# A change to a kernel

A Trainium2 kernel in Tile. Each change is traced through the code before it is run; then its result is given, and at the end why.

## The inputs

From the reference program:

~~~python
kernel_name = 'mk_perceiver_d1_seqx_r2_68bc5c'
~~~

The reference program's inputs, by name, type and shape:

~~~text
x: float32 [8, 64, 512]
ctx_1024: float32 [8, 1601, 512]
L0_xattn_W: float32 [512, 512]
L0_xattn_b: float32 [512]
L0_attn_wq: float32 [512, 1024]
L0_attn_wk: float32 [512, 1024]
L0_attn_wv: float32 [512, 1024]
L0_attn_wo: float32 [1024, 512]
L0_attn_proj: float32 [64, 64]
L0_attn_w1: float32 [512, 2048]
L0_attn_b1: float32 [2048]
L0_attn_w2: float32 [2048, 512]
L0_attn_b2: float32 [512]
L0_attn_g1: float32 [512]
L0_attn_beta1: float32 [512]
L0_attn_g2: float32 [512]
L0_attn_beta2: float32 [512]
L0_ffn_w_router: float32 [512, 8]
L0_ffn_w0: float32 [8, 512, 1024]
L0_ffn_w1: float32 [8, 512, 1024]
L0_ffn_wo: float32 [8, 1024, 512]
~~~

## The kernel

This version passes the check below.

~~~python
from contextlib import ExitStack
import concourse.bass as bass
import concourse.tile as tile
from concourse import mybir
from concourse.masks import make_identity
from concourse._compat import with_exitstack
F32 = mybir.dt.float32
AF = mybir.ActivationFunctionType
ALU = mybir.AluOpType
AX = mybir.AxisListType
P = 128
B, S, D = 8, 64, 512
LK = 1601
NT = B * S // P
KC = D // P
GK = 512
NG = LK // GK
TAIL = LK - NG * GK
H, DH = 16, 64
FF = 2048
NE, FE = 8, 1024
LN_EPS = 1e-5
RING = 13
AHEAD = 6
@with_exitstack
def perceiver_kernel(
    ctx: ExitStack,
    tc: tile.TileContext,
    x: bass.AP,
    context: bass.AP,
    xw: bass.AP,
    xb: bass.AP,
    wq: bass.AP,
    wk: bass.AP,
    wv: bass.AP,
    wo: bass.AP,
    proj: bass.AP,
    w1: bass.AP,
    b1: bass.AP,
    w2: bass.AP,
    b2: bass.AP,
    g1: bass.AP,
    beta1: bass.AP,
    g2: bass.AP,
    beta2: bass.AP,
    w_router: bass.AP,
    e_w0: bass.AP,
    e_w1: bass.AP,
    e_wo: bass.AP,
    out: bass.AP,
):
    nc = tc.nc
    const = ctx.enter_context(tc.tile_pool(name="const", bufs=1))
    resid = ctx.enter_context(tc.tile_pool(name="resid", bufs=1))
    ring = ctx.enter_context(tc.tile_pool(name="ring", bufs=RING))
    tails = ctx.enter_context(tc.tile_pool(name="tails", bufs=4))
    small = ctx.enter_context(tc.tile_pool(name="small", bufs=2))
    ps = ctx.enter_context(tc.tile_pool(name="ps", bufs=4, space=bass.MemoryType.PSUM))
    dram = ctx.enter_context(tc.tile_pool(name="dram", bufs=1, space=bass.MemoryType.DRAM))
    mn_dram = dram.tile([B * S, D], F32, name="mn_dram")
    def mm_bank(name):
        return ps.tile([P, 512], F32, tag="mm", name=name)
    def acc_bank(name):
        return ps.tile([P, 512], F32, tag="acc", name=name)
    xs = resid.tile([P, NT, D], F32, name="xs")
    x_rows = x.rearrange("(t two) s d -> t (two s) d", two=2)
    for t in range(NT):
        nc.sync.dma_start(xs[:, t, :], x_rows[t])
    streamed, order, issued = {}, [], [0]
    def stream(key, src):
        order.append((key, src))
    for t in range(NT):
        for g in range(NG):
            for h in range(2):
                src = context[2 * t + h, g * GK : (g + 1) * GK, :]
                stream(("ctx", t, g, h), src.rearrange("(p c) d -> p c d", c=GK // P))
        for h in range(2):
            stream(("tail", t, h), context[2 * t + h, NG * GK : LK, :])
    def by_rows(w, r):
        return w[r * 512 : (r + 1) * 512, :].rearrange("(c p) n -> p c n", p=P)
    def by_cols(w, n):
        return w[:, n * 512 : (n + 1) * 512].rearrange("(c p) n -> p c n", p=P)
    for n in range(2):
        stream(("wv", n), by_cols(wv, n))
    for n in range(2):
        stream(("wq", n), by_cols(wq, n))
        stream(("wk", n), by_cols(wk, n))
    for r in range(2):
        stream(("wo", r), by_rows(wo, r))
    for n in range(FF // 512):
        stream(("w1", n), by_cols(w1, n))
        stream(("w2", n), by_rows(w2, n))
    for e in range(NE):
        for n in range(FE // 512):
            stream(("e_w0", e, n), by_cols(e_w0[e], n))
            stream(("e_w1", e, n), by_cols(e_w1[e], n))
            stream(("e_wo", e, n), by_rows(e_wo[e], n))
    place = {key: i for i, (key, _) in enumerate(order)}
    def issue_to(n):
        while issued[0] < min(n, len(order)):
            key, src = order[issued[0]]
            name = "_".join(str(k) for k in key)
            if key[0] == "tail":
                t_ = tails.tile([P, D], F32, tag="tail", name=name)
                nc.sync.dma_start(t_[:TAIL, :], src)
            else:
                t_ = ring.tile([P, 4, 512], F32, tag="ring", name=name)
                nc.sync.dma_start(t_, src)
            streamed[key] = t_
            issued[0] += 1
    def need(*key):
        issue_to(place[key] + 1 + AHEAD)
        return streamed[key]
    ident = const.tile([P, P], F32, name="ident")
    make_identity(nc, ident)
    eps = const.tile([P, 1], F32, name="eps")
    nc.gpsimd.memset(eps, LN_EPS)
    xb_bc = const.tile([P, D], F32, name="xb_bc")
    nc.gpsimd.dma_start(xb_bc, xb.partition_broadcast(P))
    b2_bc = const.tile([P, D], F32, name="b2_bc")
    nc.gpsimd.dma_start(b2_bc, b2.partition_broadcast(P))
    def columns(v, n, name):
        c = const.tile([P, n], F32, name=name)
        nc.gpsimd.dma_start(c, v.rearrange("(c p) -> p c", p=P))
        return c
    g1_c = columns(g1, KC, "g1_c")
    beta1_c = columns(beta1, KC, "beta1_c")
    g2_c = columns(g2, KC, "g2_c")
    beta2_c = columns(beta2, KC, "beta2_c")
    b1_c = columns(b1, FF // P, "b1_c")
    router = const.tile([P, KC, NE], F32, name="router")
    nc.gpsimd.dma_start(router, w_router.rearrange("(c p) e -> p c e", p=P))
    proj2 = const.tile([P, P], F32, name="proj2")
    nc.gpsimd.memset(proj2, 0.0)
    for r in range(2):
        nc.gpsimd.dma_start(proj2[r * DH : (r + 1) * DH, r * DH : (r + 1) * DH], proj)
    mask = const.tile([P, P], F32, name="mask")
    nc.gpsimd.memset(mask, 1.0)
    nc.gpsimd.affine_select(
        out=mask,
        in_=mask,
        compare_op=ALU.is_ge,
        fill=0.0,
        base=0,
        pattern=[[1, P]],
        channel_multiplier=-1,
    )
    nc.gpsimd.memset(mask[0:S, S:P], 0.0)
    enum = const.tile([P, NE], F32, name="enum")
    for e in range(NE):
        nc.gpsimd.memset(enum[:, e : e + 1], float(e - NE))
    ones = const.tile([P, P], F32, name="ones")
    nc.gpsimd.memset(ones, 1.0)
    earlier = const.tile([P, P], F32, name="earlier")
    nc.gpsimd.affine_select(
        out=earlier,
        in_=ones,
        compare_op=ALU.is_gt,
        fill=0.0,
        base=0,
        pattern=[[1, P]],
        channel_multiplier=-1,
    )
    slot = const.tile([P, B * S], F32, name="slot")
    nc.gpsimd.iota(
        slot, pattern=[[1, B * S]], base=1, channel_multiplier=0, allow_small_or_imprecise_dtypes=True
    )
    token = const.tile([P, NT], F32, name="token")
    nc.gpsimd.iota(
        token, pattern=[[P, NT]], base=1, channel_multiplier=1, allow_small_or_imprecise_dtypes=True
    )
    spare = const.tile([P, 1], F32, name="spare")
    nc.gpsimd.iota(
        spare, pattern=[[0, 1]], base=B * S, channel_multiplier=1, allow_small_or_imprecise_dtypes=True
    )
    zero = const.tile([P, D], F32, name="zero")
    nc.gpsimd.memset(zero, 0.0)
    nc.gpsimd.dma_start(out[B * S :, :], zero)
    turn = [0]
    def evacuate(dst, src):
        turn[0] += 1
        if turn[0] % 2:
            nc.vector.tensor_copy(dst, src)
        else:
            nc.scalar.copy(dst, src)
    def layernorm(dst, src, name):
        mv = small.tile([P, NT, 2], F32, tag="mv", name=f"mv_{name}")
        for t in range(NT):
            st = small.tile([P, 6], F32, tag="st", name=f"st_{name}_{t}")
            nc.vector.bn_stats(st, src[:, t, :])
            nc.vector.bn_aggr(mv[:, t, :], st)
        std = small.tile([P, NT], F32, tag="std", name=f"std_{name}")
        nc.scalar.activation(std, mv[:, :, 1], AF.Sqrt, bias=eps)
        rstd = small.tile([P, NT], F32, tag="rstd", name=f"rstd_{name}")
        nc.vector.reciprocal(rstd, std)
        for t in range(NT):
            nc.vector.tensor_scalar(
                dst[:, t, :], src[:, t, :], mv[:, t, 0:1], rstd[:, t : t + 1], ALU.subtract, ALU.mult
            )
    def transposed(dst, src, name, scale=None, shift=None):
        for c in range(KC):
            bank = mm_bank(f"tr_{name}_{c}")
            for t in range(NT):
                nc.tensor.transpose(bank[:, t * P : (t + 1) * P], src[:, t, c * P : (c + 1) * P], ident)
            if scale is None:
                evacuate(dst[:, c, :], bank)
            else:
                nc.vector.tensor_scalar(
                    dst[:, c, :], bank, scale[:, c : c + 1], shift[:, c : c + 1], ALU.mult, ALU.add
                )
    with (
        tc.tile_pool(name="xa", bufs=1) as xa,
        tc.tile_pool(name="xa2", bufs=2) as xa2,
    ):
        w_sb = xa.tile([P, KC, D], F32, tag="w", name="w_sb")
        nc.sync.dma_start(w_sb, xw.rearrange("(c p) h -> p c h", p=P))
        issue_to(AHEAD)
        pn = xa.tile([P, NT, D], F32, tag="pn", name="pn")
        layernorm(pn, xs, "p")
        pb = xa.tile([P, NT], F32, name="pb")
        for t in range(NT):
            prod = xa2.tile([P, D], F32, tag="tmp", name=f"pb_{t}")
            nc.vector.scalar_tensor_tensor(
                prod, pn[:, t, :], 1.0, xb_bc, ALU.mult, ALU.mult, accum_out=pb[:, t : t + 1]
            )
        p_t = xa.tile([P, KC, B * S], F32, tag="pT", name="p_t")
        transposed(p_t, pn, "p")
        pw_t = xa.tile([P, KC, B * S], F32, tag="pn", name="pw_t")
        for hc in range(KC):
            bank = mm_bank(f"pw_{hc}")
            for oc in range(KC):
                nc.tensor.matmul(
                    bank,
                    w_sb[:, oc, hc * P : (hc + 1) * P],
                    p_t[:, oc, :],
                    start=(oc == 0),
                    stop=(oc == KC - 1),
                )
            evacuate(pw_t[:, hc, :], bank)
        w_t = xa.tile([P, KC, D], F32, tag="pT", name="w_t")
        transposed(w_t, w_sb, "w")
        def key_group(t, g, scores):
            width = GK if g < NG else TAIL
            sc = acc_bank(f"sc_{t}_{g}")
            for h in range(2):
                ct = xa2.tile([P, KC, GK], F32, tag="ctxT", name=f"ctxT_{t}_{g}_{h}")
                keys = need("ctx", t, g, h) if g < NG else need("tail", t, h)
                for c in range(KC):
                    bank = mm_bank(f"ct_{t}_{g}_{h}_{c}")
                    if g < NG:
                        for j in range(GK // P):
                            nc.tensor.transpose(
                                bank[:, j * P : (j + 1) * P], keys[:, j, c * P : (c + 1) * P], ident
                            )
                    else:
                        nc.tensor.transpose(
                            bank[:, :TAIL], keys[:TAIL, c * P : (c + 1) * P], ident[:TAIL, :TAIL]
                        )
                    evacuate(ct[:, c, :width], bank[:, :width])
                for c in range(KC):
                    nc.tensor.matmul(
                        sc[h * S : (h + 1) * S, :width],
                        pw_t[:, c, (2 * t + h) * S : (2 * t + h + 1) * S],
                        ct[:, c, :width],
                        start=(c == 0),
                        stop=(c == KC - 1),
                    )
            nc.scalar.activation(
                scores[:, g * GK : g * GK + width], sc[:, :width], AF.Identity, bias=pb[:, t : t + 1]
            )
        def attend(t, scores):
            negmax = small.tile([P, 1], F32, tag="negmax", name=f"negmax_{t}")
            nc.vector.tensor_reduce(negmax, scores, AX.X, ALU.max, negate=True)
            rowsum = small.tile([P, 1], F32, tag="rowsum", name=f"rowsum_{t}")
            nc.scalar.activation(scores, scores, AF.Exp, bias=negmax, accum_out=rowsum)
            rinv = small.tile([P, 1], F32, tag="rinv", name=f"rinv_{t}")
            nc.vector.reciprocal(rinv, rowsum)
            yield
            e_t = xa.tile([P, 4 * NG + 1, P], F32, tag="w", name=f"eT_{t}")
            for g in range(NG + 1):
                bank = mm_bank(f"et_{t}_{g}")
                if g < NG:
                    for j in range(4):
                        k = g * GK + j * P
                        nc.tensor.transpose(bank[:, j * P : (j + 1) * P], scores[:, k : k + P], ident)
                    evacuate(e_t[:, 4 * g : 4 * g + 4, :].rearrange("p j q -> p (j q)"), bank)
                else:
                    nc.tensor.transpose(bank[:TAIL, :P], scores[:, NG * GK : LK], ident)
                    evacuate(e_t[:TAIL, 4 * NG, :], bank[:TAIL, :P])
            av = acc_bank(f"av_{t}")
            for h in range(2):
                for g in range(NG):
                    for j in range(4):
                        nc.tensor.matmul(
                            av[h * S : (h + 1) * S, :],
                            e_t[:, 4 * g + j, h * S : (h + 1) * S],
                            streamed["ctx", t, g, h][:, j, :],
                            start=(g == 0 and j == 0),
                            stop=False,
                        )
                nc.tensor.matmul(
                    av[h * S : (h + 1) * S, :],
                    e_t[:TAIL, 4 * NG, h * S : (h + 1) * S],
                    streamed["tail", t, h][:TAIL, :],
                    start=False,
                    stop=True,
                )
            av_sb = xa2.tile([P, D], F32, tag="tmp", name=f"av_sb_{t}")
            nc.vector.tensor_scalar(av_sb, av, rinv, None, ALU.mult)
            bank = mm_bank(f"avt_{t}")
            for c in range(KC):
                nc.tensor.transpose(bank[:, c * P : (c + 1) * P], av_sb[:, c * P : (c + 1) * P], ident)
            av_t = xa2.tile([P, KC, P], F32, tag="avT", name=f"avT_{t}")
            evacuate(av_t.rearrange("p c q -> p (c q)"), bank)
            o = acc_bank(f"xo_{t}")
            for c in range(KC):
                nc.tensor.matmul(o, av_t[:, c, :], w_t[:, c, :], start=(c == 0), stop=(c == KC - 1))
            o_sb = xa2.tile([P, D], F32, tag="tmp", name=f"o_sb_{t}")
            nc.vector.tensor_tensor(o_sb, o, xb_bc, ALU.add)
            nc.vector.scalar_tensor_tensor(xs[:, t, :], o_sb, 0.0, xs[:, t, :], ALU.max, ALU.add)
            yield
        attending = None
        for t in range(NT):
            scores = xa2.tile([P, LK], F32, tag="scores", name=f"scores_{t}")
            for g in range(NG + 1):
                key_group(t, g, scores)
                if g == 0 and attending is not None:
                    next(attending)
            attending = attend(t, scores)
            next(attending)
        next(attending)
    xin = resid.tile([P, NT, D], F32, name="xin")
    with (
        tc.tile_pool(name="la", bufs=1) as la,
        tc.tile_pool(name="la2", bufs=2) as la2,
    ):
        layernorm(xin, xs, "xin")
        hn = la.tile([P, NT, D], F32, tag="aT", name="hn")
        layernorm(hn, xin, "h")
        h_t = la.tile([P, KC, B * S], F32, tag="hT", name="h_t")
        transposed(h_t, hn, "h", g1_c, beta1_c)
        v_sb = la.tile([P, NT, H, DH + 1], F32, tag="v", name="v_sb")
        nc.gpsimd.memset(v_sb[:, :, :, DH : DH + 1].rearrange("p t h o -> p (t h o)"), 1.0)
        for n in range(2):
            wv_n = need("wv", n)
            for t in range(NT):
                bank = mm_bank(f"v_{n}_{t}")
                for c in range(KC):
                    nc.tensor.matmul(
                        bank,
                        h_t[:, c, t * P : (t + 1) * P],
                        wv_n[:, c, :],
                        start=(c == 0),
                        stop=(c == KC - 1),
                    )
                evacuate(
                    v_sb[:, t, n * 8 : (n + 1) * 8, 0:DH], bank.rearrange("p (h e) -> p h e", e=DH)
                )
        a_t = la.tile([P, H * DH // P, B * S], F32, tag="aT", name="a_t")
        def features(j, which):
            w = need(which, j // 4)
            bank = mm_bank(f"{which}_{j}")
            for c in range(KC):
                nc.tensor.matmul(
                    bank,
                    w[:, c, (j % 4) * P : (j % 4 + 1) * P],
                    h_t[:, c, :],
                    start=(c == 0),
                    stop=(c == KC - 1),
                )
            lin = la2.tile([P, B * S], F32, tag="lin", name=f"lin_{which}_{j}")
            nc.scalar.copy(lin, bank)
            pr = acc_bank(f"pr_{which}_{j}")
            nc.tensor.matmul(pr, proj2, lin, start=True, stop=True)
            ex = la2.tile([P, B * S], F32, tag="ex", name=f"ex_{which}_{j}")
            nc.vector.tensor_scalar_min(ex, pr, 0.0)
            nc.scalar.activation(ex, ex, AF.Exp)
            phi = la2.tile([P, B * S], F32, tag=f"phi_{which}", name=f"phi_{which}_{j}")
            nc.vector.scalar_tensor_tensor(phi, pr, 0.0, ex, ALU.max, ALU.add)
            return phi
        def heads(j, q, k):
            at = la2.tile([P, NT, P], F32, tag="at", name=f"at_{j}")
            masked = []
            for r in range(2):
                rows = slice(r * DH, (r + 1) * DH)
                bank = mm_bank(f"qk_{j}_{r}")
                for t in range(NT):
                    cols = slice(t * P, (t + 1) * P)
                    nc.tensor.matmul(bank[:, cols], k[rows, cols], q[rows, cols], start=True, stop=True)
                m = la2.tile([P, NT, P], F32, tag="masked", name=f"masked_{j}_{r}")
                nc.vector.tensor_tensor(
                    m,
                    bank.rearrange("p (t q) -> p t q", t=NT),
                    mask[:, None, :].to_broadcast([P, NT, P]),
                    ALU.mult,
                )
                masked.append(m)
            for r in range(2):
                bank = acc_bank(f"num_{j}_{r}")
                num = bank[:, : NT * (DH + 1)].rearrange("p (t e) -> p t e", t=NT)
                for t in range(NT):
                    nc.tensor.matmul(
                        num[:, t, :], masked[r][:, t, :], v_sb[:, t, 2 * j + r, :], start=True, stop=True
                    )
                den = small.tile([P, NT], F32, tag="den", name=f"den_{j}_{r}")
                nc.vector.tensor_scalar_add(den, num[:, :, DH], 1e-6)
                rden = small.tile([P, NT], F32, tag="rden", name=f"rden_{j}_{r}")
                nc.vector.reciprocal(rden, den)
                nc.vector.tensor_tensor(
                    at[:, :, r * DH : (r + 1) * DH],
                    num[:, :, 0:DH],
                    rden[:, :, None].to_broadcast([P, NT, DH]),
                    ALU.mult,
                )
            bank = mm_bank(f"att_{j}")
            for t in range(NT):
                nc.tensor.transpose(bank[:, t * P : (t + 1) * P], at[:, t, :], ident)
            evacuate(a_t[:, j, :], bank)
        before = None
        for j in range(H // 2):
            qk = (features(j, "wq"), features(j, "wk"))
            if before is not None:
                heads(*before)
            before = (j, *qk)
        heads(*before)
        wo_r = [need("wo", r) for r in range(2)]
        nchunk = H * DH // P
        for t in range(NT):
            o = acc_bank(f"wo_{t}")
            for c in range(nchunk):
                nc.tensor.matmul(
                    o,
                    a_t[:, c, t * P : (t + 1) * P],
                    wo_r[c // 4][:, c % 4, :],
                    start=(c == 0),
                    stop=(c == nchunk - 1),
                )
            nc.vector.tensor_tensor(xin[:, t, :], o, xin[:, t, :], ALU.add)
        h2n = la.tile([P, NT, D], F32, tag="aT", name="h2n")
        layernorm(h2n, xin, "h2")
        h2_t = la.tile([P, KC, B * S], F32, tag="hT", name="h2_t")
        transposed(h2_t, h2n, "h2", g2_c, beta2_c)
        for t in range(NT):
            nc.gpsimd.tensor_tensor(xin[:, t, :], xin[:, t, :], b2_bc, ALU.add)
            nc.gpsimd.tensor_tensor(xs[:, t, :], xs[:, t, :], xin[:, t, :], ALU.add)
        acc = [acc_bank(f"mlp_{t}") for t in range(NT)]
        def mlp_out(f, hid):
            w = need("w2", f // 4)
            for t in range(NT):
                nc.tensor.matmul(
                    acc[t],
                    hid[:, t * P : (t + 1) * P],
                    w[:, f % 4, :],
                    start=(f == 0),
                    stop=(f == FF // P - 1),
                )
        before = None
        for f in range(FF // P):
            w = need("w1", f // 4)
            bank = mm_bank(f"hid_{f}")
            for c in range(KC):
                nc.tensor.matmul(
                    bank,
                    w[:, c, (f % 4) * P : (f % 4 + 1) * P],
                    h2_t[:, c, :],
                    start=(c == 0),
                    stop=(c == KC - 1),
                )
            hid = la2.tile([P, B * S], F32, tag="lin", name=f"hid_sb_{f}")
            nc.scalar.activation(hid, bank, AF.Gelu, bias=b1_c[:, f : f + 1])
            if before is not None:
                mlp_out(*before)
            before = (f, hid)
        mlp_out(*before)
        for t in range(NT):
            nc.vector.tensor_tensor(xs[:, t, :], acc[t], xs[:, t, :], ALU.add)
    with (
        tc.tile_pool(name="moe", bufs=1) as moe,
        tc.tile_pool(name="moe2", bufs=2) as moe2,
    ):
        mn = moe.tile([P, NT, D], F32, name="mn")
        layernorm(mn, xs, "m")
        for t in range(NT):
            nc.sync.dma_start(mn_dram[t * P : (t + 1) * P, :], mn[:, t, :])
            nc.sync.dma_start(out[t * P : (t + 1) * P, :], xs[:, t, :])
        m_t = moe.tile([P, KC, B * S], F32, name="m_t")
        transposed(m_t, mn, "m")
        bank = mm_bank("router")
        for t in range(NT):
            for c in range(KC):
                nc.tensor.matmul(
                    bank[:, t * NE : (t + 1) * NE],
                    m_t[:, c, t * P : (t + 1) * P],
                    router[:, c, :],
                    start=(c == 0),
                    stop=(c == KC - 1),
                )
        logits = moe.tile([P, NT, NE], F32, name="logits")
        nc.vector.tensor_copy(logits.rearrange("p t e -> p (t e)"), bank[:, : NT * NE])
        full = [P, NT, NE]
        enum_bc = enum[:, None, :].to_broadcast(full)
        def largest(values, name):
            top = moe.tile([P, NT], F32, name=f"top_{name}")
            nc.vector.tensor_reduce(top, values, AX.X, ALU.max)
            which = moe.tile(full, F32, name=f"which_{name}")
            nc.vector.tensor_tensor(which, values, top[:, :, None].to_broadcast(full), ALU.is_equal)
            nc.vector.tensor_tensor(which, which, enum_bc, ALU.mult)
            first = moe.tile([P, NT], F32, name=f"first_{name}")
            nc.vector.tensor_reduce(first, which, AX.X, ALU.min)
            onehot = moe.tile(full, F32, name=f"onehot_{name}")
            nc.vector.tensor_tensor(onehot, enum_bc, first[:, :, None].to_broadcast(full), ALU.is_equal)
            return top, onehot
        top1, hot1 = largest(logits, "1")
        rest = moe.tile(full, F32, name="rest")
        nc.vector.scalar_tensor_tensor(rest, hot1, -3.0e38, logits, ALU.mult, ALU.add)
        top2, hot2 = largest(rest, "2")
        e2 = moe.tile([P, NT], F32, name="e2")
        nc.vector.tensor_tensor(e2, top2, top1, ALU.subtract)
        nc.scalar.activation(e2, e2, AF.Exp)
        r1 = moe.tile([P, NT], F32, name="r1")
        nc.vector.tensor_scalar_add(r1, e2, 1.0)
        nc.vector.reciprocal(r1, r1)
        nc.vector.tensor_tensor(e2, e2, r1, ALU.mult)
        gating = moe.tile(full, F32, name="gating")
        nc.vector.tensor_tensor(gating, hot1, r1[:, :, None].to_broadcast(full), ALU.mult)
        hot2g = moe.tile(full, F32, name="hot2g")
        nc.vector.tensor_tensor(hot2g, hot2, e2[:, :, None].to_broadcast(full), ALU.mult)
        nc.vector.tensor_tensor(gating, gating, hot2g, ALU.add)
        member = moe.tile(full, F32, name="member")
        nc.vector.tensor_tensor(member, hot1, hot2, ALU.add)
        bank = mm_bank("ranks")
        for t in range(1, NT):
            nc.tensor.matmul(
                bank[:, t * NE : NT * NE],
                ones,
                member[:, 0 : NT - t, :].rearrange("p t e -> p (t e)"),
                start=(t == 1),
                stop=False,
                skip_group_check=True,
            )
        nc.tensor.matmul(
            bank[:, : NT * NE],
            earlier,
            member.rearrange("p t e -> p (t e)"),
            start=False,
            stop=True,
            skip_group_check=True,
        )
        rank = moe.tile(full, F32, name="rank")
        flat = "p t e -> p (t e)"
        nc.vector.scalar_tensor_tensor(
            rank.rearrange(flat), bank[:, : NT * NE], 1.0, member.rearrange(flat), ALU.add, ALU.mult
        )
        bank2 = mm_bank("counts")
        for t in range(NT):
            nc.tensor.matmul(
                bank2[:, :NE], ones, member[:, t, :], start=(t == 0), stop=(t == NT - 1)
            )
        counts = moe.tile([P, NE], mybir.dt.int32, name="counts")
        nc.vector.tensor_copy(counts, bank2[:, :NE])
        info = moe.tile([P, NT, NE, 2], F32, name="info")
        nc.vector.tensor_copy(info[:, :, :, 0], token[:, :, None].to_broadcast(full))
        nc.vector.tensor_copy(info[:, :, :, 1], gating)
        _, n_of = nc.values_load_multi_w_load_instructions(
            counts[0:1, :],
            min_val=0,
            max_val=B * S,
            skip_runtime_bounds_check_because="a count of the tokens' one-hot rows, at most one per token",
        )
        def gather(e, i):
            nm, tag = f"{e}_{i}", "0" if i == 0 else "more"
            held = NE if i == 0 else 2
            onehot = moe2.tile([P, NT, P], F32, tag="onehot", name=f"onehot_{nm}")
            nc.vector.tensor_tensor(
                onehot,
                slot[:, i * P : (i + 1) * P][:, None, :].to_broadcast([P, NT, P]),
                rank[:, :, e : e + 1].to_broadcast([P, NT, P]),
                ALU.is_equal,
            )
            bank = mm_bank(f"who_{nm}")
            for t in range(NT):
                nc.tensor.matmul(
                    bank[:, 0:2], onehot[:, t, :], info[:, t, e, :], start=(t == 0), stop=(t == NT - 1)
                )
            who = moe2.tile([P, 2], F32, tag=f"who{tag}", bufs=held, name=f"who_{nm}")
            nc.vector.tensor_copy(who, bank[:, 0:2])
            src = moe2.tile([P, 1], mybir.dt.uint32, tag="src", name=f"src_{nm}")
            nc.vector.tensor_scalar(src, who[:, 0:1], 1.0, 0.0, ALU.subtract, ALU.max)
            none = moe2.tile([P, 1], F32, tag="none", name=f"none_{nm}")
            nc.vector.tensor_scalar(none, who[:, 0:1], 0.0, None, ALU.is_equal)
            dst = moe2.tile([P, 1], mybir.dt.uint32, tag=f"dst{tag}", bufs=held, name=f"dst_{nm}")
            nc.vector.scalar_tensor_tensor(dst, none, spare, src, ALU.mult, ALU.add)
            xg = moe2.tile([P, D], F32, tag=f"xg{tag}", bufs=held, name=f"xg_{nm}")
            nc.gpsimd.indirect_dma_start(
                out=xg,
                out_offset=None,
                in_=mn_dram,
                in_offset=bass.IndirectOffsetOnAxis(ap=src[:, 0:1], axis=0),
                bounds_check=B * S - 1,
                oob_is_err=True,
            )
            return xg, who, dst
        def expert_tile(e, i, xg, who, dst):
            nm = f"{e}_{i}"
            bank = mm_bank(f"xgt_{nm}")
            for c in range(KC):
                nc.tensor.transpose(bank[:, c * P : (c + 1) * P], xg[:, c * P : (c + 1) * P], ident)
            xg_t = moe2.tile([P, KC, P], F32, tag="xgT", name=f"xgT_{nm}")
            evacuate(xg_t.rearrange("p c q -> p (c q)"), bank)
            hids = []
            for n in range(FE // 512):
                banks = []
                for which in ("e_w0", "e_w1"):
                    w = need(which, e, n)
                    bank = mm_bank(f"{which}_{nm}_{n}")
                    for c in range(KC):
                        nc.tensor.matmul(
                            bank, xg_t[:, c, :], w[:, c, :], start=(c == 0), stop=(c == KC - 1)
                        )
                    banks.append(bank)
                act = moe2.tile([P, 512], F32, tag="act", name=f"act_{nm}_{n}")
                nc.scalar.activation(act, banks[0], AF.Silu)
                hid = moe2.tile([P, 512], F32, tag="mid", name=f"mid_{nm}_{n}")
                nc.vector.tensor_tensor(hid, banks[1], act, ALU.mult)
                hids.append(hid)
            y = acc_bank(f"y_{nm}")
            for n in range(FE // 512):
                bank = mm_bank(f"ht_{nm}_{n}")
                for c in range(4):
                    nc.tensor.transpose(
                        bank[:, c * P : (c + 1) * P], hids[n][:, c * P : (c + 1) * P], ident
                    )
                h_t = moe2.tile([P, 4, P], F32, tag="hidT", name=f"hidT_{nm}_{n}")
                evacuate(h_t.rearrange("p c q -> p (c q)"), bank)
                w = need("e_wo", e, n)
                for c in range(4):
                    nc.tensor.matmul(
                        y,
                        h_t[:, c, :],
                        w[:, c, :],
                        start=(n == 0 and c == 0),
                        stop=(n == FE // 512 - 1 and c == 3),
                    )
            y_sb = moe2.tile([P, D], F32, tag="y", name=f"y_sb_{nm}")
            nc.scalar.activation(y_sb, y, AF.Copy, scale=who[:, 1:2])
            nc.gpsimd.indirect_dma_start(
                out=out,
                out_offset=bass.IndirectOffsetOnAxis(ap=dst[:, 0:1], axis=0),
                in_=y_sb,
                in_offset=None,
                bounds_check=B * S + P - 1,
                oob_is_err=True,
                compute_op=ALU.add,
            )
        first = [gather(e, 0) for e in range(NE)]
        for e in range(NE):
            expert_tile(e, 0, *first[e])
            with tc.If(n_of[e] > P):
                expert_tile(e, 1, *gather(e, 1))
                with tc.If(n_of[e] > 2 * P):
                    expert_tile(e, 2, *gather(e, 2))
                    with tc.If(n_of[e] > 3 * P):
                        expert_tile(e, 3, *gather(e, 3))
_INS = [
    "x",
    "ctx_1024",
    "L0_xattn_W",
    "L0_xattn_b",
    "L0_attn_wq",
    "L0_attn_wk",
    "L0_attn_wv",
    "L0_attn_wo",
    "L0_attn_proj",
    "L0_attn_w1",
    "L0_attn_b1",
    "L0_attn_w2",
    "L0_attn_b2",
    "L0_attn_g1",
    "L0_attn_beta1",
    "L0_attn_g2",
    "L0_attn_beta2",
    "L0_ffn_w_router",
    "L0_ffn_w0",
    "L0_ffn_w1",
    "L0_ffn_wo",
]
_OUTS = [((B * S + P, D), "float32")]
def kernel(**inputs):
    import numpy as _np
    import concourse.bacc as _bacc
    import concourse.tile as _tile
    from concourse import mybir as _mybir
    from concourse.bass_utils import run_bass_kernel_spmd as _run
    nc = _bacc.Bacc("TRN2", target_bir_lowering=False, num_devices=1)
    arrays, args = {}, []
    for name in _INS:
        a = _np.ascontiguousarray(inputs[name])
        arrays[f"in_{name}_dram"] = a
        args.append(
            nc.dram_tensor(f"in_{name}_dram", a.shape, _mybir.dt.from_np(a.dtype), kind="ExternalInput").ap()
        )
    for i, (shape, dtype) in enumerate(_OUTS):
        dt = _mybir.dt.from_np(_np.dtype(dtype))
        args.append(nc.dram_tensor(f"out_{i}_dram", shape, dt, kind="ExternalOutput").ap())
    with _tile.TileContext(nc) as tc:
        perceiver_kernel(tc, *args)
    r = _run(nc, [arrays], core_ids=[0])
    return r.results[0]["out_0_dram"][: B * S].reshape(B, S, D)
~~~

## The check

Each version is built for the chip and then run in the instruction-level simulator with its race detector on. The run must end, and the outputs must be finite and agree with the reference within bounds. A version can fail by a data race, a semaphore race, a deadlock, NaN or inf, wrong values, a read of memory that it has not written, or a refusal by the build. The simulator fills memory that was never written with NaN and refuses most reads of bytes that still belong to an earlier tile. Tile gives a tile its slot at its first write; tiles of one tag take their slots in the order in which the code first writes them, while other ready work may be reordered; a deadlock over slots is found when the kernel is built.

## Change 1, to the kernel above

~~~diff
--- before.py
+++ after.py
@@ -600,47 +600,52 @@
                 oob_is_err=True,
             )
             return xg, who, dst
-        def expert_tile(e, i, xg, who, dst):
-            nm = f"{e}_{i}"
+        def turned(nm, xg):
             bank = mm_bank(f"xgt_{nm}")
             for c in range(KC):
                 nc.tensor.transpose(bank[:, c * P : (c + 1) * P], xg[:, c * P : (c + 1) * P], ident)
             xg_t = moe2.tile([P, KC, P], F32, tag="xgT", name=f"xgT_{nm}")
             evacuate(xg_t.rearrange("p c q -> p (c q)"), bank)
-            hids = []
-            for n in range(FE // 512):
-                banks = []
-                for which in ("e_w0", "e_w1"):
-                    w = need(which, e, n)
-                    bank = mm_bank(f"{which}_{nm}_{n}")
-                    for c in range(KC):
-                        nc.tensor.matmul(
-                            bank, xg_t[:, c, :], w[:, c, :], start=(c == 0), stop=(c == KC - 1)
-                        )
-                    banks.append(bank)
+            return xg_t
+        def expert_tile(e, i, xg_t, who, dst, after=None):
+            nm = f"{e}_{i}"
+            def up(which, n):
+                w = need(which, e, n)
+                bank = mm_bank(f"{which}_{nm}_{n}")
+                for c in range(KC):
+                    nc.tensor.matmul(
+                        bank, xg_t[:, c, :], w[:, c, :], start=(c == 0), stop=(c == KC - 1)
+                    )
+                return bank
+            def gated(n, bank0, bank1):
                 act = moe2.tile([P, 512], F32, tag="act", name=f"act_{nm}_{n}")
-                nc.scalar.activation(act, banks[0], AF.Silu)
+                nc.scalar.activation(act, bank0, AF.Silu)
                 hid = moe2.tile([P, 512], F32, tag="mid", name=f"mid_{nm}_{n}")
-                nc.vector.tensor_tensor(hid, banks[1], act, ALU.mult)
-                hids.append(hid)
-            y = acc_bank(f"y_{nm}")
-            for n in range(FE // 512):
+                nc.vector.tensor_tensor(hid, bank1, act, ALU.mult)
+                return hid
+            def hidden_t(n, hid):
                 bank = mm_bank(f"ht_{nm}_{n}")
                 for c in range(4):
-                    nc.tensor.transpose(
-                        bank[:, c * P : (c + 1) * P], hids[n][:, c * P : (c + 1) * P], ident
-                    )
+                    nc.tensor.transpose(bank[:, c * P : (c + 1) * P], hid[:, c * P : (c + 1) * P], ident)
                 h_t = moe2.tile([P, 4, P], F32, tag="hidT", name=f"hidT_{nm}_{n}")
                 evacuate(h_t.rearrange("p c q -> p (c q)"), bank)
+                return h_t
+            def down(n, h_t, cs):
                 w = need("e_wo", e, n)
-                for c in range(4):
+                for c in cs:
                     nc.tensor.matmul(
-                        y,
-                        h_t[:, c, :],
-                        w[:, c, :],
-                        start=(n == 0 and c == 0),
-                        stop=(n == FE // 512 - 1 and c == 3),
+                        y, h_t[:, c, :], w[:, c, :], start=(n == 0 and c == 0), stop=(n == 1 and c == 3)
                     )
+            hid0 = gated(0, up("e_w0", 0), up("e_w1", 0))
+            bank0 = up("e_w0", 1)
+            h_t0 = hidden_t(0, hid0)
+            hid1 = gated(1, bank0, up("e_w1", 1))
+            y = acc_bank(f"y_{nm}")
+            down(0, h_t0, range(3))
+            h_t1 = hidden_t(1, hid1)
+            down(0, h_t0, [3])
+            said = after() if after is not None else None
+            down(1, h_t1, range(4))
             y_sb = moe2.tile([P, D], F32, tag="y", name=f"y_sb_{nm}")
             nc.scalar.activation(y_sb, y, AF.Copy, scale=who[:, 1:2])
             nc.gpsimd.indirect_dma_start(
@@ -652,15 +657,23 @@
                 oob_is_err=True,
                 compute_op=ALU.add,
             )
-        first = [gather(e, 0) for e in range(NE)]
-        for e in range(NE):
-            expert_tile(e, 0, *first[e])
-            with tc.If(n_of[e] > P):
-                expert_tile(e, 1, *gather(e, 1))
-                with tc.If(n_of[e] > 2 * P):
-                    expert_tile(e, 2, *gather(e, 2))
-                    with tc.If(n_of[e] > 3 * P):
-                        expert_tile(e, 3, *gather(e, 3))
+            return said
+        def overflow(e, i):
+            xg, who, dst = gather(e, i)
+            expert_tile(e, i, turned(f"{e}_{i}", xg), who, dst)
+        with tc.manual_schedule(engines={mybir.EngineType.PE}):
+            first = [gather(e, 0) for e in range(NE)]
+            xg_t = turned("0_0", first[0][0])
+            for e in range(NE):
+                def following(e=e):
+                    return turned(f"{e + 1}_0", first[e + 1][0]) if e + 1 < NE else None
+                xg_t = expert_tile(e, 0, xg_t, *first[e][1:], after=following)
+                with tc.If(n_of[e] > P):
+                    overflow(e, 1)
+                    with tc.If(n_of[e] > 2 * P):
+                        overflow(e, 2)
+                        with tc.If(n_of[e] > 3 * P):
+                            overflow(e, 3)
 _INS = [
     "x",
     "ctx_1024",
~~~

### Trace

1. Hunks in order, without judgement.
- Hunk 1a: `turned(nm, xg)` is split out. It takes a `mm` bank, makes four transposes and one `xgT` tile, and returns that tile.
- Hunk 1b: `expert_tile` now receives `xg_t`. It contains `up`, `gated`, `hidden_t` and `down`, using tags `mm`, `act`, `mid`, `hidT`, `acc` and the ring weights.
- Hunk 1c: the new order is up 0/0, up 1/0, up 0/1, transposes of hid0, up 1/1, three down matmuls, transposes of hid1, the fourth down matmul, `after()`, then four down matmuls.
- Hunk 2a: it returns `said`, and adds `overflow(e, i)`.
- Hunk 2b: `tc.manual_schedule(engines={mybir.EngineType.PE})` wraps the gathers and the expert loop. The next expert's `turned` is made inside the current expert.

2. Names and arguments. `first[e]` is `(xg, who, dst)`, so `*first[e][1:]` supplies `who, dst`. The call becomes `expert_tile(e, 0, xg_t, who, dst, after=following)`. `following(e=e)` binds e at definition. At e=0 it turns `first[1][0]` under the name `1_0`; at e=6 it turns `first[7][0]`; at e=7 it gives None, and no later trip uses it. `overflow` passes no `after`, so `said` is None and is dropped. `y` is read in `down` as a closure variable; `y = acc_bank(f"y_{nm}")` stands before `down(0, h_t0, range(3))`. Every name exists before its read.

3. Is the accumulation into `y` still one whole group? The order is (n,c) = (0,0),(0,1),(0,2), then hid1's transposes, (0,3), possibly the next `turned`, then (1,0) to (1,3). `start` is true only at (0,0) and `stop` only at (1,3), with FE//512 = 2. All eight products appear once. The intervening transposes go to `mm` banks, and each [P,512] fp32 tile fills one 2 KiB bank. The Trainium skill's PSUM page says a first matmul clears bits only in its own bank's written quadrants, so those transposes cannot clear the bits of `y`. The sum is the former one.

4. Can four `mm` slots deadlock with the PE in written order? For a tile, the first writes are e_w0_0 (slot a), e_w1_0 (b), e_w0_1 (c), ht_0 (d), e_w1_1, ht_1, xgt of the next.
- ht_0 reads hid0, which needs the Silu of a and the product with b. Both producers precede ht_0 on the PE, and neither reader needs a later PE instruction.
- The fifth bank, e_w1_1, needs a free slot. Bank a was freed by the Silu, which must already have run for ht_0 to start.
- ht_1 needs hid1, made from c and e_w1_1. Slot b was freed by hid0's product.
- The next xgt can take d after `evacuate` into hidT, or c or e_w1_1's slot after hid1.
Every wait points backward, so no cycle forms here.

5. The eight gathers come first: each uses one `who` bank, released by `tensor_copy(who, bank[:, 0:2])`. The fifth waits only for that copy from the first. `onehot` has two buffers, each freed by its four matmuls. Tags `who0`, `dst0` and `xg0` have eight buffers for eight live sets. Then `turned("0_0", ...)` waits for an indirect load, itself waiting on `src` and `mn_dram`, all earlier work.

6. Does `xgT` with two buffers hold? `moe2` has `bufs=2`. At expert 0, xgT_0_0 occupies one slot and is last read by `up("e_w1", 1)`. xgT_1_0 is first written in `after()`, later on the PE, in the other slot. If an overflow runs, xgT_0_1 needs a slot while xgT_1_0 stays live until expert 1. Slot 0_0 is released, so it fits.
Then xgT_0_2: would it have to take the slot of 1_0 by strict rotation? Slots come from a free pool, so it takes the one xgT_0_1 gave up after its last `up`. The same applies to 0_3. When expert 1 writes 2_0, xgT_1_0 has had its last read and the overflow's slot is free. A middle trip (e=3, tiles 3_0 and 4_0) is identical, and e=7 has only its own plus overflow tiles. At most two live at once.

7. Other two-buffer tags. `act`: act0 is read by hid0's product, act1 by hid1's. `mid`: hid0 is finished at ht_0, hid1 at ht_1. `hidT`: h_t0 is held to `down(0, h_t0, [3])`, and h_t1 is written before that, so two are live. The next user, the overflow or expert e+1, needs a slot only at its own ht_0, by which time h_t0 is over. h_t0's reader `[3]` does not wait on a third hidT. The count closes at two.

8. Ring. The call order does not change: `need("e_wo", e, 0)` follows `need("e_w1", e, 1)` as before. The farthest issue by position matters. `need("e_wo", e, 1)` has place 6e+5 relative to the expert weights and issues through 6e+11. That is expert e's six, held for the overflow, plus expert e+1's six: 12 of 13. Overflow calls ask for no farther position. `need("e_w0", e+1, 0)` brings index 6e+12, the thirteenth. The next call needs an expert-e slot, whose last conditional reader lies before it. No load needed inside an `If` waits for something after it.

9. Values live across an `If`. xgT_{e+1} is evacuated before it and read after it, and its PSUM bank is released by that evacuation. `xg0` tiles already had lifetimes across such blocks. Their ordering is generated by Tile, which tracks both write and read. The accumulating DMA into `out` keeps its text and queue, so its dependence on earlier accesses to `out` is still tracked.

10. Operand rules. Transposes take [P,128] fp32 SBUF slices and `ident`; the Silu reads one PSUM bank; the product reads one PSUM and one SBUF input, so the one-PSUM-input limit holds. No tag or buffer count grows, so SBUF space is unchanged.

11. `manual_schedule` itself, and its combination with nested `tc.If`, is implemented outside the printed lines; the Trainium skill does not say. Nothing printed shows a refusal.

12. Weighing. No printed line leads to a failure. The riskiest access is the write of xgT_{e+1} ahead of the overflow blocks. It is closed by the last `up("e_w1", 1)` preceding `after()`, leaving one of two slots for overflow tiles. The forecast is a pass, with residual doubt about the scheduling context's handling of conditional blocks.

Verdict before the run: it passes the check (chance of passing: 82 in 100).

### Result

The version deadlocked.

~~~text
DeadlockException: Deadlock detected!
Tile e_w1_2_0_3117 (needed by I-3118, InstDMACopy from kernel.py::108) is waiting for a slot of tag 'ring' of pool 'ring' (bufs=13); all of that tag's slots are held by e_w0_0_0_2319, e_w0_0_1_2387, e_w0_1_0_2786, e_w0_1_1_2806, e_w0_2_0_3110, e_w1_0_0_2339, e_w1_0_1_2415, e_w1_1_0_2793, e_w1_1_1_2820, e_wo_0_0_2367, e_wo_0_1_2435, e_wo_1_0_2804, e_wo_1_1_2850.
Tile xgT_0_1_2886 (needed by I-2861, BassTileConditionalBlock from kernel.py::671) is waiting for a slot of tag 'xgT' of pool 'moe2' (bufs=2); only 1 of that tag's slots is held (by xgT_1_0_2848), but this control-flow block can't start until as many are free as its body uses.
If the tiles on a line above must be live at the same time, raise bufs= for their tag or give some of them another tag.
  line 718, in kernel: with _tile.TileContext(nc) as tc:
~~~

## Trying a fix

Expert 0's conditional block cannot start: its body uses tag `xgT`, and with `bufs=2` the held `xgT_1_0` leaves one slot. The nested `overflow` calls write three such tiles, 0_1 to 0_3, so likely both slots must be free at entry. `xgT_1_0` comes from `after()`, written before `tc.If(n_of[e] > P)` and read only by expert 1 behind it. The ring line is the consequence: 6 + 6 weights of experts 0 and 1 plus `e_w0_2_0` hold 13, and expert 0's six wait for the block. The line `said = after() if after is not None else None` set it off. The tile that crosses the block needs a tag the body never uses. One buffer serves, since each expert's last `up` precedes `after()`, and the overflow keeps its two.

~~~diff
--- before.py
+++ after.py
@@ -601,9 +601,9 @@
             )
             return xg, who, dst
-        def turned(nm, xg):
+        def turned(nm, xg, tag="xgT0", bufs=1):
             bank = mm_bank(f"xgt_{nm}")
             for c in range(KC):
                 nc.tensor.transpose(bank[:, c * P : (c + 1) * P], xg[:, c * P : (c + 1) * P], ident)
-            xg_t = moe2.tile([P, KC, P], F32, tag="xgT", name=f"xgT_{nm}")
+            xg_t = moe2.tile([P, KC, P], F32, tag=tag, bufs=bufs, name=f"xgT_{nm}")
             evacuate(xg_t.rearrange("p c q -> p (c q)"), bank)
             return xg_t
@@ -661,5 +661,5 @@
         def overflow(e, i):
             xg, who, dst = gather(e, i)
-            expert_tile(e, i, turned(f"{e}_{i}", xg), who, dst)
+            expert_tile(e, i, turned(f"{e}_{i}", xg, "xgT", 2), who, dst)
         with tc.manual_schedule(engines={mybir.EngineType.PE}):
             first = [gather(e, 0) for e in range(NE)]
~~~

At each block both `xgT` slots are free, and `xgT_1_0` sits in `xgT0`. Its single slot passes on after `up("e_w1", 1)`, earlier on the PE than `after()`, so no wait points forward. All `mm`, `acc`, `act`, `mid` and `hidT` tiles are over before the block. The extra slot costs 2 KiB per partition; the total counts to about 204 of 208 KiB. A second fault in the scheduling context remains possible, yet unlikely. Chance of passing: 87 in 100.

The patched version passed the check.

The pass confirms that taking the crossing tile out of tag `xgT` clears both waits, and that one `xgT0` buffer is enough; it tests neither how many slots the block asks for nor the 204 KiB count, and the patched version was not run on a chip. The patch cures the fault. It keeps the whole change, including the early `turned`, and gives up 2 KiB per partition in `moe2`. The try's sentence that the crossing tile "needs a tag the body never uses" is too strict. The message also offers a larger `bufs=`: each further `xgT` buffer would cost the same 2 KiB. That was not run.

## Why change 1 failed

The rule that decides is that Tile schedules a conditional block as one unit, so the slots its body still needs, beyond those its tiles already hold, must be free before it starts, not one by one as its tiles come up. With the PE in written order, a tile that the PE reads only behind the block cannot give its slot back first. Before the change, each transposed tile was made and read inside its own `expert_tile`, so none of them lived across an `If`.

On a chip. The build stops while the instructions are being ordered, so no program exists and nothing reaches a chip.

The trace in hindsight. Step 6 went wrong at "Slot 0_0 is released, so it fits." It assumed that a conditional block takes slots one tile at a time, as straight code does. "At most two live at once" is right as a count of live tiles, but that was the wrong count. Step 7 made the same assumption for `hidT`: "The next user, the overflow or expert e+1, needs a slot only at its own ht_0". For the overflow that is false, but it did no harm there, since the last readers of both `hidT` tiles, in `down`, stand before the block.

Step 9 passed over the printed clue. It said "`xg0` tiles already had lifetimes across such blocks", but `gather` splits its tags by `"0" if i == 0 else "more"`, so the tiles of `gather` that live across a block never share a tag with the block's own. The new tile lacked that split, which the patched version supplies.

Step 8's ring count holds. Its claim that no load inside an `If` waits for something later missed that the block as a whole can wait for something later. Step 11 placed the doubt at nested `tc.If`, without reaching the slot rule. Step 12 named the right tile but called the access closed, "leaving one of two slots for overflow tiles"; one free slot was exactly what did not suffice.

To carry over. When a change makes a tile before a conditional block and reads it after, check whether the block's body uses the same tag: the slots its body still needs, beyond those its tiles already hold, must all be free before the block starts, with the held tile counted out.
